# A change to a kernel

A Trainium2 kernel in raw Bass. Each change is traced through the code before it is run; then its result is given, and at the end why.

## The inputs

From the reference program:

~~~python
kernel_name = 'mk_xattn_seq_d1_seqx_r4_17b4b7'
_drawn_inputs = setup_inputs
def setup_inputs(seed: int=0):
    np.random.seed(seed)
    _w = jnp.asarray
    def _rec_inputs():
        import jax
        import jax.numpy as jnp
        _rk = jax.random.key(seed)
        x = -0.000719 + 1.001 * jax.random.normal(jax.random.fold_in(_rk, 1), (8, 512, 320), jnp.float32)
        _lenS = 512 - jax.random.randint(jax.random.fold_in(_rk, 7), (8,), 0, max(1, 512 // 4) + 1, jnp.int32)
        _lenS2 = 512 - jax.random.randint(jax.random.fold_in(_rk, 8), (8,), 0, max(1, 512 // 4) + 1, jnp.int32)
        _ctx_2048P = jax.random.normal(jax.random.fold_in(_rk, 11), (8, 16, 512), jnp.float32)
        _ctx_2048c = jax.random.dirichlet(jax.random.fold_in(_rk, 511), 0.3 * jnp.ones((16,), jnp.float32), (8, 512))
        _ctx_2048t = jnp.einsum('bsk,bkd->bsd', _ctx_2048c, _ctx_2048P)
        _ctx_2048t = _ctx_2048t * jax.lax.rsqrt(jnp.mean(jnp.square(_ctx_2048t)) + 1e-12) * 0.953939
        ctx_2048 = 0.00257118 + 0.99863 * (_ctx_2048t + 0.3 * jax.random.normal(jax.random.fold_in(_rk, 611), (8, 512, 512), jnp.float32))
        fside_S_0 = jax.random.uniform(jax.random.fold_in(_rk, 12), (512,), jnp.float32, 0.0, 0.999706)
        return (x, ctx_2048, fside_S_0)
    x, ctx_2048, fside_S_0 = _rec_inputs()
    def _L0_xattn_setup():
        import jax, jax.numpy as jnp
        import numpy as np
        HEADS = 20
        NUM_TOKENS = 4
        IP_SCALE = 1.0
        SEM_SCALE = 0.5
        RESCALE = 1.0
        EPS = 1e-12
        def _l2norm(x, axis=-1):
            n = jnp.sqrt(jnp.sum(x * x, axis=axis, keepdims=True))
            return x / jnp.maximum(n, EPS)
        key = jax.random.key(seed)
        ks = jax.random.split(key, 10)
        B, S, C = (2, 256, 320)
        T, E = (81, 512)
        inp = {'hidden_states': jax.random.normal(ks[0], (B, S, C), jnp.float32), 'encoder_hidden_states': jax.random.normal(ks[1], (B, T, E), jnp.float32), 'spatial_mask': jax.random.uniform(ks[2], (S,), jnp.float32), 'W_q': jax.random.normal(ks[3], (C, C), jnp.float32) * C ** (-0.5), 'W_k': jax.random.normal(ks[4], (E, C), jnp.float32) * E ** (-0.5), 'W_v': jax.random.normal(ks[5], (E, C), jnp.float32) * E ** (-0.5), 'W_k_ip': jax.random.normal(ks[6], (E, C), jnp.float32) * E ** (-0.5), 'W_v_ip': jax.random.normal(ks[7], (E, C), jnp.float32) * E ** (-0.5), 'W_out': jax.random.normal(ks[8], (C, C), jnp.float32) * C ** (-0.5), 'b_out': jnp.zeros((C,), jnp.float32)}
        return inp
    _L0_xattn_all = _L0_xattn_setup()
    _L0_xattn_in = {k: v for k, v in _L0_xattn_all.items() if k in ('W_q', 'W_k', 'W_v', 'W_k_ip', 'W_v_ip', 'W_out', 'b_out')}
    del _L0_xattn_all
    return {'x': x, 'ctx_2048': ctx_2048, 'fside_S_0': fside_S_0, 'L0_xattn_W_q': _L0_xattn_in['W_q'], 'L0_xattn_W_k': _L0_xattn_in['W_k'], 'L0_xattn_W_v': _L0_xattn_in['W_v'], 'L0_xattn_W_k_ip': _L0_xattn_in['W_k_ip'], 'L0_xattn_W_v_ip': _L0_xattn_in['W_v_ip'], 'L0_xattn_W_out': _L0_xattn_in['W_out'], 'L0_xattn_b_out': _L0_xattn_in['b_out']}
def setup_inputs(seed=0):
    import zlib
    import numpy as np
    out = dict(_drawn_inputs(seed))
    spreads = {'L0_xattn_b_out': (0.0, 0.1)}
    factors = {}
    for name, (base, spread) in spreads.items():
        noise = np.random.default_rng([zlib.crc32(name.encode()), seed]).standard_normal(out[name].shape)
        drawn = base * np.exp(spread * noise) if base else spread * noise
        out[name] = jnp.asarray(drawn.astype(out[name].dtype))
    for name, factor in factors.items():
        out[name] = (out[name] * factor).astype(out[name].dtype)
    return out
~~~

## The kernel

This version passes the check below. Parts that the changes do not touch are left out, as marked.

~~~python
import concourse.bass as bass
from concourse import mybir
from contextlib import ExitStack
def xattn_kernel(
    nc: bass.Bass,
    x: bass.AP,
    ctx: bass.AP,
    spatial_mask: bass.AP,
    w_q: bass.AP,
    w_k: bass.AP,
    w_v: bass.AP,
    w_k_ip: bass.AP,
# ... lines 13 to 16 left out
):
# ... lines 18 to 23 left out
    B, S, C = x.shape
    E = ctx.shape[2]
    N_IP = 4
    T = ctx.shape[1] - N_IP
    H = 20
    D = C // H
# ... lines 30 to 33 left out
    P = 128
    ST = S // P
    TT = 4
    TP = T // TT
    ET = E // P
    CT = [(c, min(P, C - c)) for c in range(0, C, P)]
    NC = len(CT)
    HIP = H * N_IP
    ALLIP = B * N_IP
# ... lines 43 to 47 left out
    U_COLS = [T - TP * k for k in range(TT)]
    GH = [T * k for k in range(TT)]
    UL = [T * TT + sum(U_COLS[:k]) for k in range(TT)]
# ... lines 51 to 53 left out
    HEADS = B * H
    UNITS = HEADS * ST
# ... lines 56 to 63 left out
    with stack:
        def sb(name, shape, dt):
            return stack.enter_context(nc.sbuf_tensor(name, shape, dt))
        def sem(name):
            return stack.enter_context(nc.semaphore(name))
        ident = sb("ident", [P, P], fp32)
        ident16 = sb("ident16", [P, P], fp16)
        ones_row = sb("ones_row", [1, P], fp32)
        headmask = sb("headmask", [P, NC, H], fp32)
        mask_col = sb("mask_col", [P, ST], fp32)
        wq = sb("wq", [P, 2, NC, C], fp16)
        wk = sb("wk", [P, 2, ET, C], fp16)
        wvx = sb("wvx", [P, 2, ET, C + N_IP], fp16)
# ... lines 77 to 82 stand in the diff
        reduced = sb("reduced", [P, HEADS, ST, RCOLS], fp32)
        norms = sb("norms", [P, UNITS], fp32)
        x_sb = sb("x_sb", [P, 2, ST, C], fp32)
        u_sb = sb("u_sb", [TP, 2, U_ALL], fp16)
# ... lines 87 to 98 left out
        work = sb("work", [P, 2 * NC * S], fp32)
        late = sb("late", [P, 2 * NC * 3 * S // 2], fp32)
        parts = late[:, :].bitcast(bf16).rearrange("p (t a s) -> p t a s", t=2 * NC, a=3)
        q_full = work[:, 0:NC * S].rearrange("p (c s) -> p c s", c=NC)
        resid = work[:, NC * S:2 * NC * S].rearrange("p (r s) -> p r s", r=3)
        resid_v = sb("resid_v", [TP, 2, C], fp32)
        sem_raw = sb("sem_raw", [TP, TT, N_IP], fp32)
        sem_res = sb("sem_res", [TP, 2, TT, N_IP], fp32)
# ... lines 107 to 109 left out
        w_sums = sb("w_sums", [P, 3], fp32)
# ... lines 111 to 114 left out
        w_row = sb("w_row", [1, 3], fp32)
# ... lines 116 to 118 left out
        def carve(parts_n, n):
            a = spare[0:parts_n, taken[0]:taken[0] + n]
            taken[0] += n
            assert taken[0] <= HEADS * ST * RCOLS
            return a
        ctx_sb = carve(TP, TT * E).rearrange("p (k e) -> p k e", k=TT)
        ctx_t = carve(P, ET * T).bitcast(fp16).rearrange("p (a e t) -> p a e t", a=2, e=ET)
        x_t = carve(P, NC * S).bitcast(fp16).rearrange("p (a c s) -> p a c s", a=2, c=NC)
        wv_raw = carve(P, ET * C).rearrange("p (e c) -> p e c", e=ET)
# ... lines 128 to 134 stand in the diff
        wq_raw = weight[:, :, :].rearrange("p a t -> p (a t)")[:, 0:NC * C].rearrange("p (m c) -> p m c", m=NC)
        w_squares = [late[:, n * ET * C:(n + 1) * ET * C].rearrange("p (e c) -> p e c", c=C) for n in range(3)]
        ip_squares = late[0:ALLIP, 3 * ET * C:3 * ET * C + E]
        NS, U = 2 * ST * C, H * ST
# ... lines 139 to 144 stand in the diff
        norm_tmp = [over_probs[:, 2 * ST * HIP + n * U:2 * ST * HIP + (n + 1) * U] for n in range(7)]
        ip_stat3 = sb("ip_stat3", [P, 2 * ST * H], fp32)
        ip_probs_t = sb("ip_probs_t", [96, 2, S], fp32)
        over_kip = kip_bd[:, :, :, :].rearrange("p m b c -> p (m b c)")
        y_sb = over_kip[:, 0:ST * C].rearrange("p (s c) -> p s c", s=ST)
        ip_probs = over_kip[:, ST * C:ST * C + 2 * ST * HIP].rearrange("p (a s c) -> p a s c", a=2, s=ST)
        bank = [stack.enter_context(nc.psum_tensor(f"bank{j}", [P, 512], fp32)) for j in range(8)]
        def bank16(j):
            return bank[j][:, :].bitcast(fp16)
        GT_COL = [0, 0, P, 3 * P]
        S_BANK, PT_BANK, Y_BANK, O_BANK = 0, 2, 4, 6
# ... lines 156 to 163 left out
        wout_loaded = sem("wout_loaded")
        w_sums_ready = sem("w_sums_ready")
        w_top_ready = sem("w_top_ready")
        w_root_ready = sem("w_root_ready")
        w_row_ready = sem("w_row_ready")
        w_hi_split = sem("w_hi_split")
        w_split = sem("w_split")
        top_ready = sem("top_ready")
        top_root_ready = sem("top_root_ready")
# ... lines 173 to 178 stand in the diff
        bank_filled = [sem(f"bank_filled{j}") for j in range(8)]
        bank_drained = [sem(f"bank_drained{j}") for j in range(8)]
        x_loaded = sem("x_loaded")
        ctx_loaded = sem("ctx_loaded")
        x_reloaded = [sem(f"x_reloaded{par}") for par in range(2)]
        sumsq_ready = sem("sumsq_ready")
        row_max_ready = sem("row_max_ready")
        scale_row_ready = sem("scale_row_ready")
        q_full_ready = sem("q_full_ready")
        hi_split = sem("hi_split")
        mid_split = sem("mid_split")
        parts_split = sem("parts_split")
# ... lines 191 to 210 left out
        norms_done = sem("norms_done")
        out_filled = sem("out_filled")
        out_drained = sem("out_drained")
# ... lines 214 to 229 left out
        FIRST_USES = [0, 0, 0, 0, 0, 0, 0, 4]
        IP_USES, IP_AFTER = [1, 1, 1, 1, 0, 0, 0, 0], 2
        USES = [3, 3, 3, 3, 3, 3, 3, 4]
        R1 = 3
        RV = 2
# ... lines 235 to 257 stand in the diff
        SPLIT = [(0, 0), (0, 1), (1, 0)]
        IN_TILES = NC + ET
        CONSTS = 13
        def apart(eng):
            eng.sem_inc(unwatched, 1)
        block = stack.enter_context(nc.Block())
        @block.sync
        def _(sp):
# ... lines 266 to 269 left out
            for b in range(B):
                sp.dma_start(ip_rows[b * N_IP:(b + 1) * N_IP, 0, :], ctx[b, T:T + N_IP, :]).then_inc(ip_loaded, 16)
            sp.dma_start(wk_ip, w_k_ip.rearrange("(e p) c -> p e c", p=P)).then_inc(ip_weights_loaded, 16)
            sp.dma_start(wv_ip, w_v_ip.rearrange("(e p) c -> p e c", p=P)).then_inc(ip_weights_loaded, 16)
            def store_batch(b):
                for t in range(2 * NC):
                    c0, cn = CT[t % NC]
                    sp.wait_ge(parts_split, R1 + 2 * NC * b + t + 1)
# ... lines 278 to 285 left out
                sp.wait_ge(bank_drained[GT_JOB[0]], use(GT_JOB, b))
                sp.wait_ge(bank_drained[G_JOB[-1][0]], use(G_JOB[-1], b))
                sp.dma_start(u_parts[b], u_sb[:, 1, :]).then_inc(u_saved, 16)
            def next_batch(b):
                sp.wait_ge(bank_filled[XT_JOB[-1][0]], use(XT_JOB[-1], b))
                sp.dma_start(x_sb[:, 0], x_in[b + 1]).then_inc(x_loaded, 16)
# ... lines 292 to 297 stand in the diff
            def load_u(b, par):
                sp.dma_start(u_sb[:, par, :], u_parts[b]).then_inc(u_loaded, 16)
            def load_heads(b, i, blk, free):
                for r in range(RING):
                    rows = bass.ds(i * (RING * D) + r * D, D)
                    if free:
# ... lines 304 to 328 left out
            with sp.Fori(1, B // 2) as pair:
                for par in range(2):
                    sp.wait_ge(quad_filled, H * ST * (2 * pair + par - 1))
# ... lines 332 to 342 left out
            sp.wait_ge(bank_filled[XT_JOB[-1][0]], use(XT_JOB[-1], B - 1))
# ... lines 344 to 353 left out
        def _(pool):
            nc.gpsimd.memset(ident[:, :], 0.0).then_inc(consts_made, 1)
            nc.gpsimd.memset(ident16[:, :], 0.0).then_inc(consts_made, 1)
            nc.gpsimd.memset(headmask[:, :, :], 1.0).then_inc(consts_made, 1)
            nc.gpsimd.memset(ones_row[:, :], 1.0).then_inc(consts_made, 1)
# ... lines 359 to 362 left out
            nc.gpsimd.memset(wvx[:, :, :, C:C + N_IP], 0.0).then_inc(consts_made, 1)
# ... lines 364 to 368 left out
            nc.gpsimd.affine_select(out=headmask[:, :, :], in_=headmask[:, :, :], compare_op=ALU.is_ge, fill=0.0,
                                    base=0, pattern=[[P, NC], [-D, H]], channel_multiplier=1).then_inc(consts_made, 1)
            pool.wait_ge(consts_made, 12)
# ... lines 372 to 390 stand in the diff
                    r_k = resid_v[:, k % RV, :].rearrange("p (h d) -> p h d", d=D)
                    pool.wait_ge(bank_drained[j[0]], use(j, b))
                    apart(pool)
                    nc.gpsimd.tensor_copy(v_k[:, :, VW_PART:VW_PART + D], r_k).then_inc(v_mid_split, 1)
                    pool.wait_ge(v_mid_split, TT * b + k + 1)
                    nc.gpsimd.tensor_tensor(v_k[:, :, 2 * VW_PART:2 * VW_PART + D], r_k,
                                            v_k[:, :, VW_PART:VW_PART + D], ALU.subtract).then_inc(v_split, 1)
                pool.wait_ge(v_hi_split, TT * (b + 1))
                apart(pool)
                def sem_part(a):
                    return v_sb[:, :, :, a * VW_PART + D:(a + 1) * VW_PART]
                def to_heads(src):
                    return src.unsqueeze(1).broadcast_to([TP, H, TT, N_IP])
                src = sem_raw[:, :, :]
                for a in range(3):
                    nc.gpsimd.tensor_copy(sem_part(a), to_heads(src)).then_inc(sem_step, 1)
                    if a < 2:
                        pool.wait_ge(sem_step, 5 * b + 2 * a + 1)
                        nc.gpsimd.tensor_tensor(sem_res[:, a], src, sem_part(a)[:, 0, :, :],
                                                ALU.subtract).then_inc(sem_step, 1)
# ... lines 411 to 419 stand in the diff
                nc.gpsimd.tensor_tensor(weight[:, st % 2, :], probs[:, st, :], half_hi[:, st % 2, :], ALU.subtract)\
                  .then_inc(weight_ready, 1)
            def reduce_head(g, slot):
                pool.wait_ge(out_drained, 2 + 2 * g + 2)
                apart(pool)
# ... lines 425 to 443 left out
            pool.wait_ge(head_reduced, 2 + HEADS)
            def step(b, par, free):
                if free:
                    pool.wait_ge(text_t_filled, (NC + 1) * (b - 1))
                    apart(pool)
                    apart(pool)
                pool.wait_ge(inv_sum_ready, b + 1)
                apart(pool)
                red_b = reduced[:, bass.ds(b * H, H), :, 0:D]
                inv_b = inv_sum[:, par, :].rearrange("p (h s) -> p h s", s=ST)
                nc.gpsimd.tensor_tensor(text[:, par].rearrange("p s (h d) -> p h s d", d=D), red_b,
                                        inv_b.unsqueeze(3).broadcast_to([P, H, ST, D]), ALU.mult)\
                  .then_inc(text_ready, 1)
# ... lines 457 to 462 left out
        def _(act):
# ... lines 464 to 472 left out
            def scale_root(b):
                act.wait_ge(top_ready, b + 1)
                nc.scalar.activation(top[:, 1, :], top[:, 0, :], ACT.Sqrt, scale=IN_TOP ** -2).then_inc(top_root_ready, 1)
# ... lines 476 to 492 left out
            def batch(b, first, last):
# ... lines 494 to 511 left out
                def middle(t):
                    j, cn = (Q_JOB + K_JOB)[t], CT[t % NC][1]
                    n = S if t < NC else T
                    act.wait_ge(bank_drained[j[0]], use(j, b))
                    nc.scalar.activation(parts[0:cn, t, 1, 0:n], resid[0:cn, t % R1, 0:n], ACT.Copy).then_inc(mid_split, 1)
                act.wait_ge(parts_saved, 1 + 16 * 2 * NC * b)
                for t in range(2 * NC):
                    j, c0, cn = (Q_JOB + K_JOB)[t], *CT[t % NC]
                    act.wait_ge(bank_filled[j[0]], use(j, b))
                    if t < NC:
                        nc.scalar.activation(q_full[0:cn, t, :], bank[j[0]][0:cn, 0:S], ACT.Identity,
                                             scale=scale[0:cn, Q_COL:Q_COL + 1]).then_inc(q_full_ready, 1)
# ... lines 524 to 534 left out
                for k in range(TT):
                    j = V_JOB[k]
                    v_k = v_sb[:, :, k, :]
                    act.wait_ge(bank_filled[j[0]], use(j, b))
                    nc.scalar.activation(v_k[:, :, 0:D], bank[j[0]][0:TP, 0:C].rearrange("p (h d) -> p h d", d=D), ACT.Identity,
                                         scale=scale[0:TP, V_COL:V_COL + 1])
                    nc.scalar.activation(sem_raw[:, k, :], bank[j[0]][0:TP, C:C + N_IP], ACT.Identity,
                                         scale=scale[0:TP, SEM_COL:SEM_COL + 1]).then_inc(v_hi_split, 1)
                    if k == 0:
                        middle(2 * NC - 1)
                act.wait_ge(bank_filled[IPS_JOB[0]], use(IPS_JOB, b))
                apart(act)
# ... lines 547 to 554 stand in the diff
                    act.wait_ge(bank_filled[j[0]], use(j, b))
                    nc.scalar.activation(u_sb[:, 1, GH[k] + k * TP:GH[k] + T], bank[j[0]][0:TP, 0:n], ACT.Copy,
                                         scale=GRAM_SCALE).then_inc(gram_hi_split, 1)
                    if n > TP:
                        if k >= 2:
# ... lines 560 to 574 stand in the diff
            def exp(v, st, free):
                act.wait_ge(row_max_found, v + 1)
                if free:
                    act.wait_ge(norms_done, v - 1)
                nc.scalar.activation(probs[:, st, :], bank[S_BANK + st % 2][:, 0:T], ACT.Exp, bias=neg_max[:, st:st + 1])\
                  .then_inc(probs_ready, 1)
            def halve(v, st):
                act.wait_ge(probs_ready, v + 1)
                act.wait_ge(weight_ready, v + 1)
                nc.scalar.activation(half_hi[:, st % 2, :], probs[:, st, :], ACT.Copy, scale=0.5).then_inc(half_ready, 1)
# ... lines 585 to 588 left out
            def drain_out(g, pair, slot):
                act.wait_ge(out_filled, 2 * g + pair + 1)
                act.wait_ge(head_reduced, g + 1)
                nc.scalar.activation(out_raw[:, 2 * slot + pair].rearrange("p u c -> p (u c)"),
                                     bank[O_BANK + pair][:, 0:2 * VCOLS], ACT.Copy).then_inc(out_drained, 1)
# ... lines 594 to 605 left out
            with act.Fori(1, HEADS // 2) as g2:
                for slot in range(2):
                    head_steps(2 * g2 + slot, slot, False)
            hi(UNITS - 1, (ST - 1) % 2)
            for pair in range(2):
# ... lines 611 to 639 stand in the diff
                dve.wait_ge(sumsq_ready, (TT + ST) * (b + 1))
                nc.vector.tensor_reduce(row_max[0:TP, 0:1], sumsq[0:TP, 0:TT], AX.X, ALU.max)
                nc.vector.tensor_reduce(row_max[:, 1:2], sumsq[:, TT:TT + ST], AX.X, ALU.max).then_inc(row_max_ready, 1)
            def find_top(job, job_b, b):
                dve.wait_ge(bank_filled[job[0]], use(job, job_b))
                nc.vector.tensor_reduce(top[:, 0, :], bank[job[0]][0:1, 0:2 * P].rearrange("p (a t) -> p a t", a=2), AX.X, ALU.max)\
                  .then_inc(bank_drained[job[0]], 1)
                dve.wait_ge(bank_drained[job[0]], use(job, job_b))
                nc.vector.tensor_scalar(top[:, 0, :], top[:, 0, :], TINY, None, ALU.max).then_inc(top_ready, 1)
            def make_scales(b):
# ... lines 650 to 656 left out
                nc.vector.scalar_tensor_tensor(scale_row[:, 6:7], bound[:, 0:1], 2.0 * PROB_SCALE / GRAM_SCALE, bound[:, 0:1],
                                               ALU.mult, ALU.mult).then_inc(scale_row_ready, 1)
            def spread_scales(job, job_b, b):
                dve.wait_ge(bank_filled[job[0]], use(job, job_b))
# ... lines 661 to 663 left out
            nc.vector.memset(wq_raw[CT[-1][1]:P, NC - 1, :], 0.0).then_inc(wq_padded, 1)
# ... lines 665 to 667 left out
            for n, raw, loaded, count in ((2, wq_raw, wq_loaded, 32), (0, wk_raw, wk_loaded, 16), (1, wv_raw, wv_loaded, 16)):
                dve.wait_ge(loaded, count)
                nc.vector.scalar_tensor_tensor(w_squares[n][:, 0:raw.shape[1], :], raw, 1.0, raw, ALU.mult, ALU.mult,
                                               accum_out=w_sums[:, n:n + 1]).then_inc(w_sums_ready, 1)
# ... lines 672 to 674 left out
            dve.wait_ge(bank_filled[W_TOP[0]], use(W_TOP, 0))
            nc.vector.tensor_reduce(w_top[:, 0, :], bank[W_TOP[0]][0:1, 0:3 * P].rearrange("p (a t) -> p a t", a=3), AX.X, ALU.max)\
              .then_inc(bank_drained[W_TOP[0]], 1)
            dve.wait_ge(bank_drained[W_TOP[0]], use(W_TOP, 0))
# ... lines 679 to 681 left out
            nc.vector.reciprocal(w_row[:, :], w_top[:, 1, :]).then_inc(w_row_ready, 1)
            nc.vector.tensor_scalar(w_top[:, 2, 0:1], w_top[:, 1, 0:1], SCALE, None, ALU.mult).then_inc(w_row_ready, 1)
            nc.vector.tensor_copy(w_top[:, 2, 1:2], w_top[:, 1, 1:2]).then_inc(w_row_ready, 1)
            dve.wait_ge(w_row_ready, 3)
            make_scales(0)
            dve.wait_ge(bank_filled[W_SCALE[0]], use(W_SCALE, 0))
            nc.vector.tensor_copy(w_scale[:, :], bank[W_SCALE[0]][:, 0:3]).then_inc(bank_drained[W_SCALE[0]], 1)
# ... lines 689 to 694 left out
            def ip_norms():
# ... lines 696 to 703 left out
                nc.vector.tensor_scalar(ip_stat[:, 5:6], ip_stat[:, 4:5], 0.5, EPS, ALU.mult, ALU.max).then_inc(ip_step, 1)
                dve.wait_ge(ip_step, 5)
                nc.vector.reciprocal(ip_stat[:, 6:7], ip_stat[:, 5:6]).then_inc(ip_step, 1)
                dve.wait_ge(ip_step, 6)
                nc.vector.tensor_scalar(ip_rows[:, 1, :], ip_rows[:, 0, :], ip_stat[:, 6:7], None, ALU.mult).then_inc(ip_step, 1)
            def ip_tokens():
# ... lines 710 to 724 stand in the diff
                    dve.wait_ge(in_hi_split, IN_TILES * b + t + 1)
                    if t < NC:
                        cn = CT[t][1]
                        nc.vector.scalar_tensor_tensor(x_t[0:cn, 1, t, :], bank[j[0]][0:cn, 0:S], scale[0:cn, X_COL:X_COL + 1],
                                                       x_t[0:cn, 0, t, :], ALU.mult, ALU.subtract).then_inc(bank_drained[j[0]], 1)
                    else:
                        nc.vector.scalar_tensor_tensor(ctx_t[:, 1, t - NC, :], bank[j[0]][:, 0:T], scale[:, CTX_COL:CTX_COL + 1],
                                                       ctx_t[:, 0, t - NC, :], ALU.mult, ALU.subtract).then_inc(bank_drained[j[0]], 1)
# ... lines 733 to 736 left out
                def residual(t):
                    j, c0, cn = (Q_JOB + K_JOB)[t], *CT[t % NC]
                    n, col = (S, Q_COL) if t < NC else (T, K_COL)
                    dve.wait_ge(hi_split, 2 * NC * b + t + 1)
                    dve.wait_ge(parts_split, 2 * NC * b + t + 1)
# ... lines 742 to 750 left out
                for k in range(TT):
# ... lines 752 to 755 left out
                    nc.vector.scalar_tensor_tensor(resid_v[:, k % RV, :].rearrange("p (h d) -> p h d", d=D),
                                                   bank[j[0]][0:TP, 0:C].rearrange("p (h d) -> p h d", d=D),
                                                   scale[0:TP, V_COL:V_COL + 1], v_k[:, :, 0:D],
                                                   ALU.mult, ALU.subtract).then_inc(bank_drained[j[0]], 1)
# ... lines 760 to 830 left out
            ELEM = 13
            def elem(b, par, free):
                step = ELEM * b
# ... lines 834 to 866 left out
                nc.vector.tensor_tensor(ip_probs[:, par].rearrange("p s (h n) -> p h s n", n=N_IP),
                                        exp3.rearrange("p (h s) n -> p h s n", s=ST),
                                        stat.rearrange("p (h s) -> p h s", s=ST).unsqueeze(3).broadcast_to([P, H, ST, N_IP]),
                                        ALU.mult).then_inc(ip_probs_ready, 1)
# ... lines 871 to 892 left out
        def _(pe):
            pe.wait_ge(consts_made, CONSTS)
            def row(job, cols, n, i):
                return nc.tensor.transpose(bank[job[0]][0:1, i * P:i * P + n], cols[0:n, i:i + 1], ident[0:n, 0:n])
            def tops(job, job_b, b):
                pe.wait_ge(row_max_ready, b + 1)
                row(job, row_max, P, 0)
                row(job, row_max, P, 1).then_inc(bank_filled[job[0]], 1)
            def scales(job, job_b, b):
                pe.wait_ge(bank_drained[job[0]], use(job, job_b) - 1)
# ... lines 903 to 919 stand in the diff
                    last = nc.tensor.transpose(bank[0][:, e * ALLIP:(e + 1) * ALLIP], ip_rows[:, 0, e * P:(e + 1) * P],
                                               ident[0:ALLIP, 0:ALLIP])
                last.then_inc(bank_filled[0], 1)
                pe.wait_ge(ip_step, 7)
                pe.wait_ge(bank_drained[1], ip_use(1) - 1)
                for e in range(ET):
                    last = nc.tensor.transpose(bank[1][:, e * ALLIP:(e + 1) * ALLIP], ip_rows[:, 1, e * P:(e + 1) * P],
                                               ident[0:ALLIP, 0:ALLIP])
                last.then_inc(bank_filled[1], 1)
                pe.wait_ge(ip_weights_loaded, 32)
                pe.wait_ge(bank_drained[0], ip_use(0))
                for j, w in ((2, wk_ip), (3, wv_ip)):
                    pe.wait_ge(bank_drained[j], ip_use(j) - 1)
                    for m, (c0, cn) in enumerate(CT):
                        for e in range(ET):
# ... lines 935 to 949 stand in the diff
                    if not isinstance(count, int) or count > 0:
                        pe.wait_ge(bank_drained[job[0]], count)
                def products(out, terms):
                    n = 0
                    for stationary, moving in terms:
                        for a, m in SPLIT:
                            n += 1
                            last = nc.tensor.matmul(out, stationary(a), moving(m), start=(n == 1), stop=(n == len(SPLIT) * len(terms)))
# ... lines 958 to 961 left out
                for c, (c0, cn) in enumerate(CT):
                    j = XT_JOB[c]
                    for s in range(ST):
                        last = nc.tensor.transpose(bank[j[0]][0:cn, s * P:(s + 1) * P], x_sb[:, 0, s, c0:c0 + cn], ident[:, :])
                    last.then_inc(bank_filled[j[0]], 1)
                pe.wait_ge(ctx_loaded, 16 * (b + 1))
                for e in range(ET):
                    j = CT_JOB[e]
                    free(j)
                    for k in range(TT):
                        last = nc.tensor.transpose(bank[j[0]][:, k * TP:(k + 1) * TP], ctx_sb[:, k, e * P:(e + 1) * P],
# ... lines 973 to 978 stand in the diff
                    pe.wait_ge(bank_drained[XT_JOB[-1][0]], use(XT_JOB[-1], b))
                    free(j)
                    products(bank[j[0]][0:cn, 0:S],
                             [(lambda a, c=c, rn=rn: wq[0:rn, a, c, c0:c0 + cn], lambda a, c=c, rn=rn: x_t[0:rn, a, c, :])
                              for c, (r0, rn) in enumerate(CT)]).then_inc(bank_filled[j[0]], 1)
                if first:
                    pe.wait_ge(w_split, 2)
                pe.wait_ge(bank_drained[CT_JOB[-1][0]], use(CT_JOB[-1], b))
                for m, (c0, cn) in enumerate(CT):
                    j = K_JOB[m]
                    free(j)
                    products(bank[j[0]][0:cn, 0:T],
                             [(lambda a, e=e: wk[:, a, e, c0:c0 + cn], lambda a, e=e: ctx_t[:, a, e, :])
                              for e in range(ET)]).then_inc(bank_filled[j[0]], 1)
                if first:
                    ip_tokens()
                if first:
                    pe.wait_ge(w_split, 3)
                pe.wait_ge(ip_cols_ready, b + 1)
                for k in range(TT):
                    j = V_JOB[k]
                    free(j)
# ... lines 1001 to 1006 stand in the diff
                    products(bank[j[0]][0:TP, 0:U_COLS[k]],
                             [(lambda a, e=e: ctx_t[:, a, e, k * TP:(k + 1) * TP], lambda a, e=e: ctx_t[:, a, e, k * TP:T])
                              for e in range(ET)]).then_inc(bank_filled[j[0]], 1)
                gram(0)
                free(TOP_JOB)
                if last_batch:
# ... lines 1013 to 1028 stand in the diff
                    pe.sem_inc(bank_filled[SCALE_JOB[0]], 1)
                else:
                    scales(SCALE_JOB, b, b + 1)
                gram(2)
                gram(3)
                free(GT_JOB)
                pe.wait_ge(gram_hi_split, TT * b + TT - 1)
                for k in range(1, TT):
                    for i in range(k):
                        last = nc.tensor.transpose(bank16(GT_JOB[0])[0:TP, GT_COL[k] + i * P:GT_COL[k] + i * P + TP],
# ... lines 1039 to 1045 stand in the diff
            for j in range(8):
                pe.wait_ge(bank_drained[j], end_of_phase1(j))
            def scores(r, st, blk, u, free):
                if st == 0:
                    pe.wait_ge(head_loaded[r], 16 * 10 * (blk + 1))
                if free:
# ... lines 1052 to 1054 left out
            def transposes(st, u):
                pe.wait_ge(probs_ready, u + 1)
                for k in range(TT):
                    last = nc.tensor.transpose(bank[PT_BANK + st % 2][0:TP, k * P:(k + 1) * P],
                                               probs[:, st, k * TP:(k + 1) * TP], ident[:, :])
                last.then_inc(probs_t_filled, 1)
            def unit(j, u, blk, par, ahead):
# ... lines 1062 to 1068 left out
                pe.wait_ge(norms_done, u + 1)
                if st % 2 == 0:
                    pe.wait_ge(out_drained, BLK // 2 * blk + j // 2 + 1)
                for k in range(TT):
# ... lines 1073 to 1075 left out
                    last = nc.tensor.matmul(y[:, k * TP:T], hi_k, u_sb[:, par, UL[k]:UL[k] + U_COLS[k]], start=False,
                                            stop=(k == TT - 1))
                last.then_inc(quad_filled, 1)
                pe.wait_ge(lo_ready, u + 1)
                for k in range(TT):
                    last = nc.tensor.matmul(o, probs_lo[:, st % 2, k * P:(k + 1) * P], v_ring[:, r, k, :], start=False,
                                            stop=(k == TT - 1))
                if st % 2 == 1:
                    last.then_inc(out_filled, 1)
# ... lines 1085 to 1090 left out
            with pe.Fori(0, B // 2 - 1) as pair:
                for par in range(2):
                    pe.wait_ge(u_loaded, 16 * (2 * pair + par + 1))
                    apart(pe)
                    with pe.Fori(0, BLOCKS) as i:
                        heads(BLOCKS * (2 * pair + par) + i, par, False)
            pe.wait_ge(u_loaded, 16 * (B - 1))
            with pe.Fori(0, BLOCKS) as i:
                heads(BLOCKS * (B - 2) + i, 0, False)
            pe.wait_ge(u_loaded, 16 * B)
# ... lines 1101 to 1108 stand in the diff
                    pe.wait_ge(text_t_ready, (NC + 1) * b)
                for c, (c0, cn) in enumerate(CT):
                    for s in range(ST):
                        last = nc.tensor.transpose(bank[c][0:cn, s * P:(s + 1) * P], text[:, par, s, c0:c0 + cn], ident[:, :])
                    last.then_inc(text_t_filled, 1)
                pe.wait_ge(ip_probs_ready, b + 1)
                for s in range(ST):
                    last = nc.tensor.transpose(bank[NC][0:HIP, s * P:(s + 1) * P], ip_probs[:, par, s, :], ident[:, :])
                last.then_inc(text_t_filled, 1)
            def project(b, par, free):
                pe.wait_ge(text_t_ready, (NC + 1) * (b + 1))
                for s in range(ST):
                    if free:
                        pe.wait_ge(y_ready, ST * (b - 1) + s + 1)
                    y = bank[4 + s][:, 0:C]
                    for c, (c0, cn) in enumerate(CT):
                        nc.tensor.matmul(y, text_t[0:cn, par, c, s * P:(s + 1) * P], wout[0:cn, c, :], start=(c == 0), stop=False)
# ... lines 1126 to 1131 stand in the diff
            with pe.Fori(1, B // 2) as pair:
                text_transposes(2 * pair, 0, True)
                project(2 * pair - 1, 1, True)
                text_transposes(2 * pair + 1, 1, True)
                project(2 * pair, 0, True)
# ... lines 1137 to 1154 left out
~~~

## The check

Each version is built for the chip and then run in the instruction-level simulator with its race detector on. The run must end, and the outputs must be finite and agree with the reference within bounds. A version can fail by a data race, a semaphore race, a deadlock, NaN or inf, wrong values, a read of memory that it has not written, or a refusal by the build. The simulator fills memory that was never written with NaN and refuses most reads of bytes that still belong to an earlier tile.

## Change 1, to the kernel above

~~~diff
--- before.py
+++ after.py
@@ -77,6 +77,7 @@
         wout = sb("wout", [P, NC, C], fp32)
         kip_bd = sb("kip_bd", [P, NC, B, HIP], fp32)
         ip_scores = sb("ip_scores", [P, B, H, ST, N_IP], fp32)
+        vip = sb("vip", [P, NC, ALLIP], fp32)
         vw = sb("vw", [96, B, C], fp32)
         scale = sb("scale", [P, 6], fp32)
         norm_scale = sb("norm_scale", [P, B], fp32)
@@ -128,7 +129,7 @@
         ipn_t = carve(P, ET * ALLIP).bitcast(fp16).rearrange("p (a e i) -> p a e i", a=2, e=ET)
         wk_ip = carve(P, ET * C).rearrange("p (e c) -> p e c", e=ET)
         wv_ip = carve(P, ET * C).rearrange("p (e c) -> p e c", e=ET)
-        vip_bd = carve(P, NC * B * HIP).rearrange("p (m b c) -> p m b c", m=NC, b=B)
+        kip_batch = carve(P, NC * HIP).rearrange("p (m c) -> p m c", m=NC)
         ip_rows = carve(ALLIP, 2 * E).rearrange("p (a e) -> p a e", a=2)
         ip_t = carve(P, ET * ALLIP).rearrange("p (e i) -> p e i", e=ET)
         wk_raw = probs[:, :, :].rearrange("p s t -> p (s t)")[:, 0:ET * C].rearrange("p (e c) -> p e c", e=ET)
@@ -139,6 +140,7 @@
         text = late[:, 0:NS].rearrange("p (a s c) -> p a s c", a=2, s=ST)
         square, root = (late[:, NS + n * UNITS:NS + (n + 1) * UNITS] for n in range(2))
         inv_sum = late[:, NS + 2 * UNITS:NS + 2 * UNITS + 2 * U].rearrange("p (a u) -> p a u", a=2)
+        vip_bd = work[:, 0:NC * B * HIP].rearrange("p (m b c) -> p m b c", m=NC, b=B)
         text_t = work[:, :].rearrange("p (a c s) -> p a c s", a=2, c=NC)
         over_probs = probs[:, :, :].rearrange("p s t -> p (s t)")
         fused, ip_exp = (over_probs[:, n * ST * HIP:(n + 1) * ST * HIP] for n in range(2))
@@ -173,6 +175,10 @@
         in_hi_split = sem("in_hi_split")
         ipn_hi_split = sem("ipn_hi_split")
         ip_cols_ready = sem("ip_cols_ready")
+        kip_ready = sem("kip_ready")
+        vip_bd_ready = sem("vip_bd_ready")
+        vw_filled = sem("vw_filled")
+        vw_ready = sem("vw_ready")
         late_loaded = sem("late_loaded")
         ip_step = sem("ip_step")
         ip_root = sem("ip_root")
@@ -235,23 +241,21 @@
         Q_JOB = [(0, 2), (1, 2), (2, 2)]
         XT_JOB = [(0, 1), (1, 1), (2, 1)]
         CT_JOB = [(3, 1), (4, 1), (5, 1), (6, 1)]
-        TOP_JOB, SCALE_JOB = (7, 1), (7, 3)
+        TOP_JOB, SCALE_JOB = (7, 2), (7, 3)
         W_TOP, TOP_0, W_SCALE, SCALE_0 = (7, -3), (7, -2), (7, -1), (7, 0)
         K_JOB = [(3, 2), (4, 2), (5, 2)]
         V_JOB = [(6, 2), (2, 3), (0, 3), (1, 3)]
-        IPS_JOB = (7, 2)
+        IPS_JOB = (7, 1)
         G_JOB, GT_JOB = [(4, 3), (5, 3), (6, 3), (7, 4)], (3, 3)
         def use(job, b):
             j, n = job
             if isinstance(b, int) and b == 0:
                 return FIRST_USES[j] + n + (IP_USES[j] if n > IP_AFTER else 0)
-            return FIRST_USES[j] + IP_USES[j] + 1 + USES[j] * b + n
+            return FIRST_USES[j] + IP_USES[j] + USES[j] * b + n
         def ip_use(j):
             return FIRST_USES[j] + IP_AFTER + 1
-        def vw_use(j):
-            return FIRST_USES[j] + IP_USES[j] + USES[j] + 1
         def end_of_phase1(j):
-            return FIRST_USES[j] + IP_USES[j] + 1 + USES[j] * B
+            return FIRST_USES[j] + IP_USES[j] + USES[j] * B
         CTX_COL, X_COL, K_COL, V_COL, SEM_COL, Q_COL = range(6)
         IN_TOP = 2.0 ** 14
         GRAM_SCALE = GRAM_TOP / IN_TOP ** 2
@@ -292,6 +296,7 @@
                 sp.wait_ge(bank_filled[CT_JOB[-1][0]], use(CT_JOB[-1], b))
                 sp.dma_start(ctx_sb, ctx_in[b + 1]).then_inc(ctx_loaded, 16)
                 store_batch(b)
+            sp.wait_ge(row_max_ready, 1)
             next_batch(0)
             with sp.Fori(1, B - 1) as b:
                 next_batch(b)
@@ -372,19 +377,32 @@
             nc.gpsimd.affine_select(out=headmask[:, :, :], in_=headmask[:, :, :], compare_op=ALU.is_ge, fill=0.0,
                                     base=D - 1, pattern=[[-P, NC], [D, H]], channel_multiplier=-1)\
               .then_inc(consts_made, 1)
+            def block_diagonal(bd, src):
+                for m in range(NC):
+                    tokens = src[:, m, :].rearrange("p (b n) -> p b n", b=B)
+                    last = nc.gpsimd.tensor_tensor(
+                        bd[:, m].rearrange("p b (h n) -> p b h n", n=N_IP), tokens.unsqueeze(2).broadcast_to([P, B, H, N_IP]),
+                        headmask[:, m, :].unsqueeze(1).unsqueeze(3).broadcast_to([P, B, H, N_IP]), ALU.mult)
+                return last
             pool.sem_inc(parts_split, R1)
             pool.sem_inc(v_split, RV)
             pool.sem_inc(head_reduced, 2)
             pool.sem_inc(weight_ready, 2)
             for saved in (parts_saved, v_saved, u_saved):
                 pool.sem_inc(saved, 1)
-            def batch(b):
+            def batch(b, first):
                 for t in range(2 * NC):
                     cn = CT[t % NC][1]
                     n = S if t < NC else T
                     pool.wait_ge(mid_split, 2 * NC * b + t + 1)
                     nc.gpsimd.tensor_tensor(parts[0:cn, t, 2, 0:n], resid[0:cn, t % R1, 0:n], parts[0:cn, t, 1, 0:n],
                                             ALU.subtract).then_inc(parts_split, 1)
+                if first:
+                    pool.wait_ge(bank_drained[2], ip_use(2))
+                else:
+                    pool.wait_ge(bank_filled[IPS_JOB[0]], use(IPS_JOB, b - 1))
+                apart(pool)
+                nc.gpsimd.tensor_copy(kip_batch, kip_bd[:, :, b, :]).then_inc(kip_ready, 1)
                 for k in range(TT):
                     j = V_JOB[k]
                     v_k = v_sb[:, :, k, :]
@@ -411,9 +429,12 @@
                         pool.wait_ge(sem_step, 5 * b + 2 * a + 2)
                         apart(pool)
                         src = sem_res[:, a]
-            batch(0)
+            batch(0, True)
             with pool.Fori(1, B) as b:
-                batch(b)
+                batch(b, False)
+            pool.wait_ge(bank_filled[IPS_JOB[0]], use(IPS_JOB, B - 1))
+            pool.wait_ge(parts_split, R1 + 2 * NC * B)
+            block_diagonal(vip_bd, vip).then_inc(vip_bd_ready, 1)
             def weigh(v, st):
                 pool.wait_ge(half_ready, v + 1)
                 pool.wait_ge(norms_done, v + 1)
@@ -547,8 +568,6 @@
                 nc.scalar.activation(ip_scores[:, b].rearrange("p h s n -> p s h n"),
                                      bank[IPS_JOB[0]][:, 0:ST * HIP].rearrange("p (s h n) -> p s h n", s=ST, n=N_IP), ACT.Copy)\
                   .then_inc(bank_drained[IPS_JOB[0]], 1)
-                if not last:
-                    scale_root(b + 1)
                 act.wait_ge(u_saved, 1 + 16 * b)
                 for k in range(TT):
                     j, n = G_JOB[k], U_COLS[k]
@@ -560,15 +579,14 @@
                             act.wait_ge(bank_drained[G_JOB[k - 2][0]], use(G_JOB[k - 2], b))
                         nc.scalar.activation(gram_hi2[:, k % 2, 0:n - TP], bank[j[0]][0:TP, TP:n], ACT.Copy,
                                              scale=2.0 * GRAM_SCALE).then_inc(gram_hi2_split, 1)
+                    if k == 0 and not last:
+                        scale_root(b + 1)
                 act.wait_ge(bank_filled[GT_JOB[0]], use(GT_JOB, b))
                 for k in range(1, TT):
                     src = bank16(GT_JOB[0])[0:TP, GT_COL[k]:GT_COL[k] + k * P].rearrange("p (i t) -> p i t", t=P)[:, :, 0:TP]
                     last_copy = nc.scalar.activation(u_sb[:, 1, GH[k]:GH[k] + k * TP].rearrange("p (i t) -> p i t", t=TP), src, ACT.Copy)
                 last_copy.then_inc(bank_drained[GT_JOB[0]], 1)
             batch(0, True, False)
-            for b in range(B):
-                act.wait_ge(bank_filled[b], vw_use(b))
-                nc.scalar.activation(vw[0:HIP, b, :], bank[b][0:HIP, 0:C], ACT.Copy).then_inc(bank_drained[b], 1)
             with act.Fori(1, B - 1) as b:
                 batch(b, False, False)
             batch(B - 1, False, True)
@@ -611,29 +629,38 @@
                 drain_out(HEADS - 1, pair, 1)
             act.wait_ge(square_ready, 1)
             nc.scalar.activation(root, square, ACT.Sqrt).then_inc(root_ready, 1)
-            def step(b, par):
+            def ip_exps(b):
                 act.wait_ge(ip_fused, b + 1)
                 nc.scalar.activation(ip_exp, fused, ACT.Exp, scale=SEM_SCALE).then_inc(ip_exp_ready, 1)
+            def step(b, par):
                 for c, (c0, cn) in enumerate(CT):
                     act.wait_ge(text_t_filled, (NC + 1) * b + c + 1)
                     nc.scalar.activation(text_t[0:cn, par, c, :], bank[c][0:cn, 0:S], ACT.Copy).then_inc(text_t_ready, 1)
                 act.wait_ge(text_t_filled, (NC + 1) * b + NC + 1)
                 nc.scalar.activation(ip_probs_t[0:HIP, par, :], bank[NC][0:HIP, 0:S], ACT.Copy).then_inc(text_t_ready, 1)
-            with act.Fori(0, B // 2) as pair:
+            ip_exps(0)
+            for b in range(B):
+                act.wait_ge(vw_filled, b + 1)
+                nc.scalar.activation(vw[0:HIP, b, :], bank[b][0:HIP, 0:C], ACT.Copy).then_inc(vw_ready, 1)
+            step(0, 0)
+            ip_exps(1)
+            step(1, 1)
+            with act.Fori(1, B // 2) as pair:
                 for par in range(2):
+                    ip_exps(2 * pair + par)
                     step(2 * pair + par, par)
         @block.vector
         def _(dve):
             dve.sem_inc(norms_done, 2)
             dve.sem_inc(out_drained, 2)
             def squares(b):
-                for k in range(TT + ST):
+                for n_done, k in enumerate([*range(TT, TT + ST), *range(TT)]):
                     if k == 0:
                         dve.wait_ge(ctx_loaded, 16 * (b + 1))
                     if k == TT:
                         dve.wait_ge(x_loaded, 16 * (b + 1))
-                    if k >= 2:
-                        dve.wait_ge(sumsq_ready, (TT + ST) * b + k - 1)
+                    if n_done >= 2:
+                        dve.wait_ge(sumsq_ready, (TT + ST) * b + n_done - 1)
                     a, n, pn = (ctx_sb[:, k, :], E, TP) if k < TT else (x_sb[:, 0, k - TT, :], C, P)
                     nc.vector.scalar_tensor_tensor(discard[0:pn, k % 2, 0:n], a, 1.0, a, ALU.mult, ALU.mult,
                                                    accum_out=sumsq[0:pn, k:k + 1]).then_inc(sumsq_ready, 1)
@@ -710,15 +737,18 @@
                 dve.wait_ge(ipn_hi_split, 1)
                 nc.vector.scalar_tensor_tensor(ipn_t[:, 1], bank[1][:, 0:ET * ALLIP].rearrange("p (e i) -> p e i", e=ET), IN_TOP,
                                                ipn_t[:, 0], ALU.mult, ALU.subtract).then_inc(bank_drained[1], 1)
-                for j, bd in ((2, kip_bd), (3, vip_bd)):
-                    dve.wait_ge(bank_filled[j], ip_use(j))
-                    for m, (c0, cn) in enumerate(CT):
-                        src = bank[j][0:cn, m * ALLIP:(m + 1) * ALLIP].rearrange("p (b n) -> p b n", b=B)
-                        last = nc.vector.tensor_tensor(
-                            bd[0:cn, m].rearrange("p b (h n) -> p b h n", n=N_IP),
-                            src.unsqueeze(2).broadcast_to([cn, B, H, N_IP]),
-                            headmask[0:cn, m, :].unsqueeze(1).unsqueeze(3).broadcast_to([cn, B, H, N_IP]), ALU.mult)
-                    last.then_inc(bank_drained[j], 1)
+                dve.wait_ge(bank_filled[2], ip_use(2))
+                for m, (c0, cn) in enumerate(CT):
+                    src = bank[2][0:cn, m * ALLIP:(m + 1) * ALLIP].rearrange("p (b n) -> p b n", b=B)
+                    last = nc.vector.tensor_tensor(
+                        kip_bd[0:cn, m].rearrange("p b (h n) -> p b h n", n=N_IP),
+                        src.unsqueeze(2).broadcast_to([cn, B, H, N_IP]),
+                        headmask[0:cn, m, :].unsqueeze(1).unsqueeze(3).broadcast_to([cn, B, H, N_IP]), ALU.mult)
+                last.then_inc(bank_drained[2], 1)
+                dve.wait_ge(bank_filled[3], ip_use(3))
+                for m, (c0, cn) in enumerate(CT):
+                    last = nc.vector.tensor_copy(vip[0:cn, m, :], bank[3][0:cn, m * ALLIP:(m + 1) * ALLIP])
+                last.then_inc(bank_drained[3], 1)
             def batch(b, first, last):
                 for t in range(IN_TILES):
                     j = (XT_JOB + CT_JOB)[t]
@@ -903,17 +933,18 @@
                 pe.wait_ge(scale_row_ready, 4 * (b + 1))
                 nc.tensor.matmul(bank[job[0]][:, 0:7], ones_row[:, :], scale_row[:, :], start=True, stop=True)\
                   .then_inc(bank_filled[job[0]], 1)
-            pe.wait_ge(w_sums_ready, 3)
-            for i in range(3):
-                last = row(W_TOP, w_sums, P, i)
-            last.then_inc(bank_filled[W_TOP[0]], 1)
-            pe.wait_ge(bank_drained[W_TOP[0]], use(W_TOP, 0))
-            tops(TOP_0, 0, 0)
-            pe.wait_ge(bank_drained[TOP_0[0]], use(TOP_0, 0))
-            pe.wait_ge(w_row_ready, 1)
-            nc.tensor.matmul(bank[W_SCALE[0]][:, 0:3], ones_row[:, :], w_row[:, :], start=True, stop=True)\
-              .then_inc(bank_filled[W_SCALE[0]], 1)
-            scales(SCALE_0, 0, 0)
+            def first_scales():
+                pe.wait_ge(w_sums_ready, 3)
+                for i in range(3):
+                    last = row(W_TOP, w_sums, P, i)
+                last.then_inc(bank_filled[W_TOP[0]], 1)
+                pe.wait_ge(bank_drained[W_TOP[0]], use(W_TOP, 0))
+                tops(TOP_0, 0, 0)
+                pe.wait_ge(bank_drained[TOP_0[0]], use(TOP_0, 0))
+                pe.wait_ge(w_row_ready, 1)
+                nc.tensor.matmul(bank[W_SCALE[0]][:, 0:3], ones_row[:, :], w_row[:, :], start=True, stop=True)\
+                  .then_inc(bank_filled[W_SCALE[0]], 1)
+                scales(SCALE_0, 0, 0)
             def ip_tokens():
                 pe.wait_ge(bank_drained[0], ip_use(0) - 1)
                 for e in range(ET):
@@ -935,15 +966,6 @@
                             last = nc.tensor.matmul(bank[j][0:cn, m * ALLIP:(m + 1) * ALLIP], w[:, e, c0:c0 + cn], ip_t[:, e, :],
                                                     start=(e == 0), stop=(e == ET - 1))
                     last.then_inc(bank_filled[j], 1)
-            def ip_outputs():
-                pe.wait_ge(wout_loaded, 32)
-                pe.wait_ge(bank_drained[3], ip_use(3))
-                for b in range(B):
-                    pe.wait_ge(bank_drained[b], vw_use(b) - 1)
-                    for c, (r0, rn) in enumerate(CT):
-                        last = nc.tensor.matmul(bank[b][0:HIP, 0:C], vip_bd[0:rn, c, b, :], wout[0:rn, c, :],
-                                                start=(c == 0), stop=(c == NC - 1))
-                    last.then_inc(bank_filled[b], 1)
             def batch(b, first, last_batch):
                 def free(job):
                     count = use(job, b) - 1
@@ -973,6 +995,7 @@
                                                    ident[0:TP, 0:TP])
                     last.then_inc(bank_filled[j[0]], 1)
                 if first:
+                    first_scales()
                     pe.wait_ge(w_split, 1)
                 for m, (c0, cn) in enumerate(CT):
                     j = Q_JOB[m]
@@ -1001,6 +1024,15 @@
                     products(bank[j[0]][0:TP, 0:C + N_IP],
                              [(lambda a, e=e: ctx_t[:, a, e, k * TP:(k + 1) * TP], lambda a, e=e: wvx[:, a, e, :])
                               for e in range(ET)]).then_inc(bank_filled[j[0]], 1)
+                free(IPS_JOB)
+                pe.wait_ge(q_full_ready, NC * (b + 1))
+                pe.wait_ge(kip_ready, b + 1)
+                for s in range(ST):
+                    for c, (r0, rn) in enumerate(CT):
+                        h0, h1 = r0 // D * N_IP, (r0 + rn) // D * N_IP
+                        last = nc.tensor.matmul(bank[IPS_JOB[0]][:, s * HIP + h0:s * HIP + h1], q_full[0:rn, c, s * P:(s + 1) * P],
+                                                kip_batch[0:rn, c, h0:h1], start=True, stop=True)
+                last.then_inc(bank_filled[IPS_JOB[0]], 1)
                 def gram(k):
                     j = G_JOB[k]
                     free(j)
@@ -1013,16 +1045,6 @@
                     pe.sem_inc(bank_filled[TOP_JOB[0]], 1)
                 else:
                     tops(TOP_JOB, b, b + 1)
-                free(IPS_JOB)
-                pe.wait_ge(q_full_ready, NC * (b + 1))
-                if first:
-                    pe.wait_ge(bank_drained[2], ip_use(2))
-                for s in range(ST):
-                    for c, (r0, rn) in enumerate(CT):
-                        h0, h1 = r0 // D * N_IP, (r0 + rn) // D * N_IP
-                        last = nc.tensor.matmul(bank[IPS_JOB[0]][:, s * HIP + h0:s * HIP + h1], q_full[0:rn, c, s * P:(s + 1) * P],
-                                                kip_bd[0:rn, c, b, h0:h1], start=True, stop=True)
-                last.then_inc(bank_filled[IPS_JOB[0]], 1)
                 gram(1)
                 if last_batch:
                     free(SCALE_JOB)
@@ -1039,7 +1061,6 @@
                                                    u_sb[:, 1, GH[i] + k * TP:GH[i] + (k + 1) * TP], ident16[0:TP, 0:TP])
                 last.then_inc(bank_filled[GT_JOB[0]], 1)
             batch(0, True, False)
-            ip_outputs()
             with pe.Fori(1, B - 1) as b:
                 batch(b, False, False)
             batch(B - 1, False, True)
@@ -1101,8 +1122,16 @@
             with pe.Fori(0, BLOCKS - 1) as i:
                 heads(BLOCKS * (B - 1) + i, 1, False)
             heads(BLOCKS * B - 1, 1, True)
-            pe.wait_ge(norms_done, 2 + UNITS)
-            pe.wait_ge(out_drained, 2 + 2 * HEADS)
+            pe.wait_ge(wout_loaded, 32)
+            pe.wait_ge(vip_bd_ready, 1)
+            for b in range(B):
+                if b == Y_BANK:
+                    pe.wait_ge(norms_done, 2 + UNITS)
+                    pe.wait_ge(out_drained, 2 + 2 * HEADS)
+                for c, (r0, rn) in enumerate(CT):
+                    last = nc.tensor.matmul(bank[b][0:HIP, 0:C], vip_bd[0:rn, c, b, :], wout[0:rn, c, :],
+                                            start=(c == 0), stop=(c == NC - 1))
+                last.then_inc(vw_filled, 1)
             def text_transposes(b, par, free):
                 pe.wait_ge(text_ready, b + 1)
                 if free:
@@ -1126,6 +1155,7 @@
                     nc.tensor.matmul(y, ip_probs_t[0:HIP + 1, par, s * P:(s + 1) * P], vw[0:HIP + 1, b, :], start=False,
                                      stop=True).then_inc(y_filled, 1)
             pe.wait_ge(late_loaded, 16 * (1 + B))
+            pe.wait_ge(vw_ready, B)
             text_transposes(0, 0, False)
             text_transposes(1, 1, True)
             project(0, 0, False)
~~~

### Trace

1. Hunks in order.
- Buffers: `vip` [128, 3, 32] fp32 is added (384 bytes per partition). The carve `vip_bd` (1920 words) becomes `kip_batch` (240 words). `vip_bd` becomes a view of `work[:, 0:1920]`.
- Semaphores added: `kip_ready`, `vip_bd_ready`, `vw_filled`, `vw_ready`.
- Numbering: TOP and IPS swap uses of bank 7; `use` and `end_of_phase1` lose their +1; `vw_use` goes.
- SP: a `row_max_ready` wait precedes `next_batch(0)`.
- Pool: `block_diagonal`, a copy into `kip_batch` per batch, and `vip_bd` built after the last batch.
- ACT: `scale_root` moves behind the first gram copy; the vw copies move after the heads; `step` is split.
- DVE: `squares` takes x first; `vip` is plainly copied from bank 3.
- PE: `first_scales` runs after the input transposes; IPS moves before `gram(0)`; the vw products move after the heads.

2. Sizes. B=8, S=512, C=320, so ST=4, T=508, TP=127, NC=3, HIP=80, ALLIP=32. CT is (0,128), (128,128), (256,64). `work` has 3072 words, so 1920 fit. The carve total shrinks by 1680 words, and growth is 384 bytes.

3. Do the bank counts still close? The removed vw job used each of the eight banks once, which is the removed +1. Bank 7 at b=0: W_TOP 1, TOP_0 2, W_SCALE 3, SCALE_0 4, IPS 5, TOP 6, SCALE 7, G 8. At b=1, IPS is 4+0+4+1=9. At b=7, G is 4+28+4=36, equal to `end_of_phase1(7)`. Bank 0 at b=0: XT 1, Q 2, ip 3, V 4; at b=1, XT is 0+1+3+1=5. The PE issue order matches these numbers.

4. Can first-batch waits form a cycle? XT and CT fill banks 0 to 6 undrained, and `first_scales` needs only bank 7, so DVE can obtain the scales and drain them. IPS waits `kip_ready` 1. Pool reaches that copy after `mid_split` 6, and the sixth `middle` is issued by ACT after V job 0. PE issues all V jobs before IPS, so it does not hold V back. Pool also waits `bank_drained[2]` 3, reached by the DVE `kip_bd` products. No cycle appears. TOP waits for the IPS drain, which ACT issues before `scale_root`; `gram(0)` precedes TOP on PE and its ACT copy precedes `scale_root`. The DVE lines around `find_top` in the batch are left out.

5. May x be reloaded too early? XT now precedes the first scales, so `bank_filled` XT no longer implies that DVE has finished the squares. `sp.wait_ge(row_max_ready, 1)` covers this, since the row maximum waits `sumsq_ready` 8. In `squares` the order 4,5,6,7,0,1,2,3 still alternates `k % 2`, and `n_done - 1` gives the wait two instructions back. This closes.

6. Is `kip_batch` overwritten under PE? For b≥1 Pool waits `bank_filled[7]` at `use(IPS_JOB, b - 1)`: 5 for b=1, 9 for b=2, 29 for b=7. IPS(b-1) has finished reading by then, and PE waits `kip_ready` b+1. The ordering closes.

7. Does `vip_bd` collide with `q_full` or `resid`? It covers all of `q_full` and words 1536 to 1919, which are columns 0 to 383 of resid slot 0. Pool waits the last IPS fill and `parts_split` 3+48, behind the residual writes and middle reads. Later, ACT writes `text_t` over it only after waiting on all eight `vw_filled`. This closes.

8. Which rows of the new copies have been written? DVE writes `vip[0:cn, m, :]`, thus rows 0 to 127 for m=0 and m=1, and rows 0 to 63 for m=2. `vip` is a new tensor of its own, and no other diff line writes it. The left-out lines are unchanged and cannot name it.
Pool reads `tokens = src[:, m, :]` broadcast to `[P, B, H, N_IP]`. At m=2 it takes rows 64 to 127 as an input, so 64 partitions by 32 words are read that no instruction wrote.
Does the mask save it? For p≥64 at m=2, p+256≥320 lies outside every head, so `headmask` is 0 there. The read is still made, and 0 times NaN is NaN in the product.
Do the consumers stay clear? PE reads `vip_bd[0:rn, c, b, :]`, with rn=64 for c=2, so the NaN rows do not reach the output. Only the read and the intermediate are at fault. The check names a read of unwritten memory as a failure by itself.

9. The same question for `kip_bd`: the printed DVE writes are `kip_bd[0:cn, m]`, and the old PE read used `[0:rn]`. The new `nc.gpsimd.tensor_copy(kip_batch, kip_bd[:, :, b, :])` takes all 128 rows, so rows 64 to 127 of m=2 are read in batch 0. A memset of `kip_bd` could stand among the left-out Pool lines, so this earlier case is not certain; `vip` is. The kernel does pad elsewhere when whole partitions are read: `nc.vector.memset(wq_raw[CT[-1][1]:P, NC - 1, :], 0.0)`. No such line exists for `vip`.

10. The phase-end products. Banks 0 to 3 are rewritten after PE waited `probs_ready` and `lo_ready` of the last unit, which follow the reads of the score and transposed banks as far as printed. Banks 4 to 7 wait `norms_done` 2+UNITS and `out_drained` 2+2·HEADS at `b == Y_BANK`. `pe.wait_ge(vw_ready, B)` guards the later reuse and the reads of `vw`. `wout_loaded` 32 is kept. The ACT order exp 0, vw, step 0, exp 1, step 1 keeps the original relation of exps and steps.

11. Operand legality. Pool touches only SBUF in its new instructions, as the Trainium skill's PSUM page demands (GpSimd has no PSUM access). The four-dimensional broadcasts have the form DVE used before.

12. Weighing. Counts, ordering and banks close as printed. The certain fault is the Pool read of `vip[64:128, 2, :]`, perhaps preceded by the `kip_bd` read in batch 0. It occurs on every schedule. It may be reported as NaN on the way, but its cause is a read of unwritten SBUF. Some chance of passing remains if the NaN rows, which never reach a matmul, are tolerated. The forecast is a read of memory never written.

Verdict before the run: it reads memory that it has not written, or goes out of bounds (chance of passing: 20 in 100).

### Result

The version read memory that it had not written, or went out of bounds.

~~~text
RuntimeError: Attempt to read data for sbuf tensor kip_bd (id: 15) accessed memory that's partially uninitialized
~~~

## Trying a fix

Step 9 found it: the message names kip_bd, whose rows 64 to 127 of chunk m=2 the Pool copy into kip_batch reads unwritten. Step 8's vip rows are the same slip. Zeros from DVE ahead of each tensor's last signal supply both without narrowing any read.

~~~diff
--- before.py
+++ after.py
@@ -738,4 +738,6 @@
                 nc.vector.scalar_tensor_tensor(ipn_t[:, 1], bank[1][:, 0:ET * ALLIP].rearrange("p (e i) -> p e i", e=ET), IN_TOP,
                                                ipn_t[:, 0], ALU.mult, ALU.subtract).then_inc(bank_drained[1], 1)
+                nc.vector.memset(kip_bd[CT[-1][1]:P, NC - 1, :, :], 0.0)
+                nc.vector.memset(vip[CT[-1][1]:P, NC - 1, :], 0.0)
                 dve.wait_ge(bank_filled[2], ip_use(2))
                 for m, (c0, cn) in enumerate(CT):
~~~

Both memsets precede the DVE instructions that raise bank_drained[2] and bank_drained[3], so the Pool copy and, through PE's later IPS fill, block_diagonal see rows 64 to 127 written. No count or space total changes, and the rows are disjoint from the products. The remaining risk is a second fault in the moved phase-end work, such as a race over work or banks 0 to 3, that the early stop hid. Chance of passing: 77 in 100.

The patched version passed the check.

The run confirms that written rows in `kip_bd` and `vip` let change 1 pass; it was not run on a chip. The patch removes both unwritten reads: the rows hold zeros before Pool reads them. By the code PE reads only `kip_batch[0:rn, c, h0:h1]` and `vip_bd[0:rn, c, b, :]`, so on a chip the zeros would likely change no output, and the patch mainly satisfies the check. It keeps the whole change, at the price of two DVE memsets. The `vip` memset was never tested alone. Cutting the Pool operands to `[0:cn]` is another place to mend.

## Why change 1 failed

A Pool copy's read of unwritten SBUF is refused by the check, whatever later becomes of the values. Before change 1 the PE operand `kip_bd[0:rn, c, b, h0:h1]` kept to the written rows. By the code, a chip would likely be unharmed (not run): the copy is elementwise, and PE reads only `kip_batch[0:rn, c, h0:h1]`, so the stray rows reach no matmul.

The trace in hindsight. Step 9 named the line that makes the reported read, but left it uncertain, because a memset "could stand among the left-out Pool lines". Step 12 therefore rested its verdict on the twin in `vip`, with the `kip_bd` read only as "perhaps preceded". The result settles the doubt: the rows were not all written, and that read comes first, in batch 0.

Step 8's `vip` fault follows from the printed lines. The failing run stopped before reaching it, and the patched version writes those rows too.

Step 4 on `find_top` and step 10 on the score and transpose banks rested partly on left-out lines. The passing run bears their conclusions out in the simulator.

To carry over. When a change adds a copy or product over all partitions of a tensor whose last chunk is written only on `[0:cn]`, compare the rows read with the rows written for that chunk, even if the later matmul reads only the valid rows.
